# A change to a kernel

A Trainium2 kernel in raw Bass. Each change is traced through the code before it is run; then its result is given, and at the end why.

## The inputs

The reference program's inputs, by name, type and shape:

~~~text
x: float32 [32, 128, 512]
cond_1024: float32 [32, 512]
L0_cond_weight: float32 [512, 512]
L1_cond_Wx: float32 [512, 512]
L1_cond_Wh: float32 [512, 512]
L1_cond_b: float32 [512]
L2_cond_base_layer: float32 [512, 512]
L2_cond_w1: float32 [512, 512]
L2_cond_b1: float32 [512]
L2_cond_w2: float32 [512, 8192]
L2_cond_b2: float32 [8192]
L2_cond_ln_g: float32 [512]
L2_cond_ln_b: float32 [512]
L3_cond_Wx: float32 [512, 2048]
L3_cond_Wh: float32 [512, 2048]
L3_cond_b: float32 [2048]
~~~

## The kernel

This version passes the check below. Parts that the changes do not touch are left out, as marked.

~~~python
import concourse.bass as bass
from concourse import mybir
from contextlib import ExitStack
B, T, D, H, RANK = 32, 128, 512, 512, 8
P = 128
KC = D // P
STEPS = 4
TOK = STEPS * B
TILES = T // STEPS
LAG = 2
GATES = 4
GW = GATES * P
RH = RANK // 2
BH = B // 2
FB = P // KC
ZN = STEPS * BH
RING = 4
TOP = 13
WH3_TOP = 4
LEAST = 2.0 ** -30
X1_SHIFT = 5
X2_SHIFT = 6
Z_SHIFT = 23
X3_TOP = 2
X2_RING = 5
XT_RING = 4
LN_EPS = 1e-5
L0_EPS = 1e-8
def build(nc, xT, condT, cond, w0, wx1, wh1, b1T, base, hw1, hb1T, hw2, hb2, ln_g, ln_b, wx3, wh3, b3, out):
# ... lines 30 to 32 left out
    ALU = mybir.AluOpType
    ACT = mybir.ActivationFunctionType
    AX = mybir.AxisListType
    ctx = ExitStack()
    with ctx:
        def sb(name, shape, dt=fp32):
            return ctx.enter_context(nc.sbuf_tensor(name, shape, dt))
        def sem(name):
            return ctx.enter_context(nc.semaphore(name))
        def bank(name):
            return ctx.enter_context(nc.psum_tensor(name, [P, 512], fp32))
# ... lines 44 to 54 left out
        def wx3_part(part, k):
            return parts16[:, WX3_PARTS[k], part]
        def wh3_part(part, k):
            return parts16[:, WH3_PARTS[k], part]
        def wx3_staged(k):
            return big[:, WX3_STAGED[k]]
        def wh3_staged(k):
            return big[:, WH3_STAGED[k]]
# ... lines 63 to 73 left out
        dT = sb("dT", [P, KC, B])
        rows = sb("rows", [P, 4, D])
        ln_rows = rows[0:B]
        ae = ln_rows[:, 0]
        a_rows, b_rows = rows[:, 0:2], rows[:, 2:4]
        stats, moments, ln_s = ln_rows[:, 3, 0:6], ln_rows[:, 3, 8:10], ln_rows[:, 3, 12:16]
        absmax = sb("absmax", [P, 18])
# ... lines 81 to 86 left out
        s_wx3, s_wh3 = l3_scales[:, 0:1], l3_scales[:, 1:2]
        un_wh3 = sb("un_wh3", [P, 1])
        un_rnn = sb("un_rnn", [P, 1])
        sum_link = sb("sum_link", [P, 2])
        link = sb("link", [P, 2])
        x3_cap = sb("x3_cap", [P, 1])
        bounds = sb("bounds", [P, 3])
        q_scale = sb("q_scale", [P, 2])
        m_part = sb("m_part", [P, XT_RING])
        m_all = sb("m_all", [P, XT_RING])
        m_least = sb("m_least", [P, 3])
        m_exp = sb("m_exp", [P, XT_RING, 3])
        m_scale = sb("m_scale", [P, XT_RING, 3])
        m_shift = sb("m_shift", [P, 3])
        tile_p = sb("tile_p", [P, XT_RING, 2])
        tile_s = sb("tile_s", [P, TILES, 5])
        tile_g = sb("tile_g", [P, TILES, 5])
        tile_un = sb("tile_un", [P, TILES, 3])
        unused = sb("unused", [P, 1])
        d_un = sb("d_un", [P, KC, B])
        x2_ring = sb("x2_ring", [P, X2_RING, KC * TOK])
        x2T = [x2_ring[:, q].rearrange("p (k t b) -> p k t b", k=KC, t=STEPS) for q in range(X2_RING)]
        b2_sb = x2_ring[0:2 * RANK, X2_RING - 1]
        gates_ring = sb("gates_ring", [P, 2, GW])
        gates_sb = [gates_ring[:, q] for q in range(2)]
        unused16 = gates_ring[:].rearrange("p q n -> p (q n)").bitcast(fp16)
        late = sb("late", [P, KC * D])
        x3T = [late[:, TOK * KC * q:TOK * KC * (q + 1)].rearrange("p (k t b) -> p k t b", k=KC, t=STEPS) for q in range(2)]
        kept = late[:, 1024:1024 + P]
        lstm_hs = late[:, 1024 + P:1024 + P + P // 2].bitcast(fp16)
        zm = sb("zm", [P, 2, STEPS, BH])
        zm16 = sb("zm16", [P, 2, 2, STEPS * BH], fp16)
        xT_sb = [sb(f"xT_sb{q}", [P, KC, STEPS, B]) for q in range(XT_RING)]
        xsT = sb("xsT", [P, KC, STEPS, B])
        x1T = [sb(f"x1T{q}", [P, KC, STEPS, B]) for q in range(2)]
        xw1T = sb("xw1T", [P, KC, STEPS, B])
        xs16 = sb("xs16", [P, 2, KC, TOK], fp16)
        x1_16 = sb("x1_16", [P, 2, KC, TOK], fp16)
        x2_16 = sb("x2_16", [P, 2, KC, TOK], fp16)
        b3_sb = rows[:, 0]
        x3_16 = [rows[:, 1 + q].bitcast(fp16).rearrange("p (h k n) -> p h k n", h=2, k=KC) for q in range(2)]
        x3_lr = rows[:, 3]
        rnn_half = sb("rnn_half", [P, KC, B])
        rnn_pre = sb("rnn_pre", [P, KC, B])
        newton = sb("newton", [P, KC, B])
        rnn_h16 = sb("rnn_h16", [P, KC, 2, B], fp16)
        cell = sb("cell", [P, P])
        added = sb("added", [P, P])
        cell_tanh = sb("cell_tanh", [P, P])
        lstm_h = sb("lstm_h", [P, P])
        lstm_hT = sb("lstm_hT", [P, KC, B])
        lstm_h16 = sb("lstm_h16", [P, 2, KC, B], fp16)
        folded = x1T[1][:].rearrange("p k t b -> p (k t b)")
        ysq, aeT, hyperT = (x[:].rearrange("p (k b) -> p k b", b=B) for x in (added, cell_tanh, lstm_h))
        var_d, root_d, newton_d = rnn_half[:], rnn_pre[:], newton[:]
        ps_l0 = bank("ps_l0")
        ps_l1 = bank("ps_l1")
        ps_rnn = bank("ps_rnn")
        ps_z = bank("ps_z")
        ps_x3 = bank("ps_x3")
        ps_gates = [bank("ps_gates0"), bank("ps_gates1")]
        ps_lr = bank("ps_lr")
        ps_turned = [ps_x3, ps_lr]
        ps_rows = [ps_gates[0], ps_gates[1], ps_gates[0], ps_gates[1]]
        ps_b = [ps_l0, ps_l1]
        ld_cond = sem("ld_cond")
        ld_rows = sem("ld_rows")
        ld_hb1 = sem("ld_hb1")
        ld_w0 = sem("ld_w0")
        ld_wh1 = sem("ld_wh1")
        ld_wx1 = sem("ld_wx1")
        ld_w1 = sem("ld_w1")
        ld_wh3 = [sem(f"ld_wh3_{k}") for k in range(KC)]
        ld_wx3 = [sem(f"ld_wx3_{k}") for k in range(KC)]
        ld_base = sem("ld_base")
        ld_b1 = sem("ld_b1")
        ld_b2 = sem("ld_b2")
        ld_b3 = sem("ld_b3")
        ld_ring = [sem(f"ld_ring{n}") for n in range(RING)]
        ld_x = [sem(f"ld_x{q}") for q in range(XT_RING)]
        st_out = [sem("st_out0"), sem("st_out1")]
        ident_cleared = sem("ident_cleared")
        consts_ready = sem("consts_ready")
        folds_ready = sem("folds_ready")
        ys_ready = sem("ys_ready")
        dve_set = sem("dve_set")
        sq_ready = sem("sq_ready")
        dsum_parts, dsum_moved = sem("dsum_parts"), sem("dsum_moved")
        u_parts, u_moved = sem("u_parts"), sem("u_moved")
        dsum_ready = sem("dsum_ready")
        ln_var_ready = sem("ln_var_ready")
        ln_root_ready = sem("ln_root_ready")
        d_var_ready = sem("d_var_ready")
        d_root_ready = sem("d_root_ready")
        ae_ready = sem("ae_ready")
        aeT_ps = sem("aeT_ps")
        aeT_ready = sem("aeT_ready")
        u_ps = sem("u_ps")
        u_ready = sem("u_ready")
        hyper_ready = sem("hyper_ready")
        cond_max_ready = sem("cond_max_ready")
        base_ready = sem("base_ready")
        b_max_ready = sem("b_max_ready")
        a_max_ready = sem("a_max_ready")
        absmax_spread = sem("absmax_spread")
        w0_scale_ready, wx1_scale_ready = sem("w0_scale_ready"), sem("wx1_scale_ready")
        wh1_scale_ready = sem("wh1_scale_ready")
        h_scale_ready = sem("h_scale_ready")
        wx3_scale_ready, wh3_scale_ready = sem("wx3_scale_ready"), sem("wh3_scale_ready")
        a_scale_ready, base_scale_ready, b_scale_ready = sem("a_scale_ready"), sem("base_scale_ready"), sem("b_scale_ready")
        h0_hi, h0_lo = sem("h0_hi"), sem("h0_lo")
        w0_hi_ready, w0_lo_ready = sem("w0_hi_ready"), sem("w0_lo_ready")
        wx1_hi_ready, wx1_lo_ready = sem("wx1_hi_ready"), sem("wx1_lo_ready")
        wh1_hi_ready, wh1_lo_ready = sem("wh1_hi_ready"), sem("wh1_lo_ready")
        wh3_hi_ready, wh3_lo_ready = sem("wh3_hi_ready"), sem("wh3_lo_ready")
        wx3_hi_ready, wx3_lo_ready = sem("wx3_hi_ready"), sem("wx3_lo_ready")
        a_hi_ready, a_lo_ready = sem("a_hi_ready"), sem("a_lo_ready")
        b_hi_ready, b_lo_ready = sem("b_hi_ready"), sem("b_lo_ready")
        base_hi_ready, base_lo_ready = sem("base_hi_ready"), sem("base_lo_ready")
        w2_used = sem("w2_used")
        rows_ready = sem("rows_ready")
        b_ps = sem("b_ps")
        a_ps = sem("a_ps")
        m_ready = sem("m_ready")
        m_spread = sem("m_spread")
        tile_s_chain = sem("tile_s_chain")
        tile_s_ready = sem("tile_s_ready")
        tile_g_ready = sem("tile_g_ready")
        tile_un_ready = sem("tile_un_ready")
# ... lines 216 to 223 left out
        xw1_ps = sem("xw1_ps")
        xw1_ready = sem("xw1_ready")
        z_ready = sem("z_ready")
        zm_ready = sem("zm_ready")
        base_ps, lr_ps = sem("base_ps"), sem("lr_ps")
        lr_ready = sem("lr_ready")
# ... lines 230 to 249 left out
        def a_turned(n, half):
            return ps_turned[n][:].rearrange("p (c b) -> p c b", b=B)[:, :, BH * half:BH * half + BH]
        def a_part(a, n, half):
            return a[:, half, 2 * n:2 * n + 2].rearrange("p k c -> p (k c)").rearrange("p (c b) -> p c b", b=BH)
        def by_row(w):
            return w.rearrange("(k p) n -> p k n", k=KC)
        def tile_columns(w, j):
            return w.rearrange("p (k g j q) -> p j g k q", k=KC, g=GATES, q=B)[:, j]
        def by_gate(x):
            return x.rearrange("p (g k q) -> p g k q", g=GATES, q=B)
        def by_chunk(x):
            return x.rearrange("p (k q) -> p k q", q=B)
        def loaded(w):
            return w.rearrange("p (k n) -> p k n", k=KC)
        def flat(w):
            return w.rearrange("p k n -> p (k n)")
        def chunks_of(half):
            return slice(half * KC // 2, (half + 1) * KC // 2)
        def columns_of(half):
            return slice(half * KC * GW // 2, (half + 1) * KC * GW // 2)
        block = ctx.enter_context(nc.Block())
        AHEAD = STEPS * LAG
        def in_l0(i):
            return i + 1 < TILES
        def in_rnn(i):
            return i < TILES
        def in_l2(i):
            return i - LAG + 1 < TILES
        def wait(engine, sem_, value):
            if value > 0:
                engine.wait_ge(sem_, value)
        def x_landed(engine, c):
            engine.wait_ge(ld_x[c % XT_RING], 16 * (c // XT_RING + 1))
        @block.sync
        def _(sp):
            def load_weight(w, slot, landed):
                sp.dma_start(big[:, slot].rearrange("p (k n) -> p k n", k=KC), by_row(w)).then_inc(landed, 16)
            def load_x(c):
                sp.dma_start(xT_sb[c % XT_RING][:].rearrange("p k t b -> p (k t b)"),
                             xT[c].rearrange("p j t b -> p (j t b)")).then_inc(ld_x[c % XT_RING], 16)
            def load_w2(n):
                q, k = n // KC, n % KC
                sp.dma_start(ring[:, n % RING].rearrange("p (j n) -> p j n", j=RH),
                             hw2[q // 2, RH * (q % 2):RH * (q % 2 + 1), P * k:P * k + P].rearrange("j p n -> p j n"))\
                  .then_inc(ld_ring[n % RING], 16)
# ... lines 295 to 308 left out
            for n in range(RING, 2 * RING):
                sp.wait_ge(w2_used, n - RING + 1)
                load_w2(n)
            sp.dma_start(late[:].rearrange("p (k n) -> p k n", k=KC), by_row(base)).then_inc(ld_base, 16)
# ... lines 313 to 322 left out
            for n in range(2 * RING, 4 * KC):
                sp.wait_ge(w2_used, n - RING + 1)
                load_w2(n)
            for n in range(RING):
# ... lines 327 to 334 left out
            load_x(XT_RING)
            for i in range(LAG, TILES + LAG):
                a, c = i - LAG, i + XT_RING - 1
                if c < TILES:
                    sp.wait_ge(x1_ready, i)
# ... lines 340 to 346 left out
        def _(pool):
            MAX = bass.bass_isa.ReduceOp.max
# ... lines 349 to 353 left out
            def spread(columns):
                nc.gpsimd.partition_all_reduce(absmax_all[:, columns], absmax[:, columns], P, MAX)\
                  .then_inc(absmax_spread, 1)
            def spread_x(column, n):
                columns = slice(column, column + n)
                nc.gpsimd.partition_all_reduce(m_all[:, columns], m_part[:, columns], P, MAX).then_inc(m_spread, n)
            def xs(c):
                x_landed(pool, c)
                pool.wait_ge(xs_lo_ready, c)
                nc.gpsimd.tensor_tensor(xsT[:], xT_sb[c % XT_RING][:], ysT[:].unsqueeze(2).broadcast_to([P, KC, STEPS, B]),
                                        ALU.mult).then_inc(xs_ready, 1)
# ... lines 365 to 383 left out
            spread(slice(12, 16))
            pool.wait_ge(b_max_ready, 2)
            spread(slice(16, 18))
            pool.wait_ge(wh3_lo_ready, 2 * KC)
            xs(LAG + 1)
            for i in range(LAG, TILES - 2):
                pool.wait_ge(m_ready, i + 3)
                pool.wait_ge(tile_s_ready, i + 2)
# ... lines 392 to 394 left out
        def _(act):
            def high(out_, in_, scale):
                return nc.scalar.activation(out_, in_, ACT.Copy, scale=scale)
            def squares(out_, in_, column):
                return nc.scalar.activation(out_, in_, ACT.Square, accum_out=absmax[:, column:column + 1]).then_inc(sq_ready, 1)
            def unused_squares(in_, column, count):
                act.wait_ge(sq_ready, count)
                squares(unused16, in_, column)
            def w0_high(half):
                act.wait_ge(w0_scale_ready, 1)
                high(w0_hi[:, chunks_of(half)], loaded(big[:, W0_SLOT])[:, chunks_of(half)], s_w0).then_inc(w0_hi_ready, 1)
            def wx1_high(half):
                act.wait_ge(wx1_scale_ready, 1)
                high(wx1_hi[:, chunks_of(half)], loaded(big[:, WX1_SLOT])[:, chunks_of(half)], s_wx1).then_inc(wx1_hi_ready, 1)
            def wh1_high(k):
                act.wait_ge(wh1_scale_ready, 1)
                high(wh1_hi[:, k], loaded(big[:, WH1_SLOT])[:, k], s_wh1).then_inc(wh1_hi_ready, 1)
            def xs_high(c):
                act.wait_ge(tile_s_ready, c + 1)
                act.wait_ge(xs_ready, c + 1)
                wait(act, l0_ps, c)
                high(xs16[:, 0], xsT[:].rearrange("p k t b -> p k (t b)"), tile_s[:, c, 0:1]).then_inc(xs_hi_ready, 1)
            def x1_high(c):
                act.wait_ge(x1_ready, c + 1)
                wait(act, xw1_ps, c)
                high(x1_16[:, 0], x1T[c % 2][:].rearrange("p k t b -> p k (t b)"), tile_s[:, c, 1:2])\
                    .then_inc(x1_hi_ready, 1)
            def wx3_squares(k):
                act.wait_ge(ld_wx3[k], 16)
                unused_squares(wx3_staged(k), 8 + k, 3 + k)
            def wh3_squares(k):
                act.wait_ge(ld_wh3[k], 16)
                unused_squares(wh3_staged(k), 12 + k, 4 + KC + k)
            def base_squares():
                act.wait_ge(base_ready, KC)
                unused_squares(late[:], 4, 3 + KC)
            def wx3_high(k, half):
                if k == 0 and half == 0:
                    act.wait_ge(wx3_scale_ready, 1)
                    act.wait_ge(dsum_parts, 1)
                wait(act, wx3_lo_ready, 2 * k - 1)
                high(wx3_part(0, k)[:, columns_of(half)], wx3_staged(k)[:, columns_of(half)], s_wx3).then_inc(wx3_hi_ready, 1)
            def wh3_high(k, half):
                if k == 0 and half == 0:
                    act.wait_ge(wh3_scale_ready, 1)
                    act.wait_ge(wx3_lo_ready, 2 * KC)
                wait(act, wh3_lo_ready, 2 * k - 1)
                high(wh3_part(0, k)[:, columns_of(half)], wh3_staged(k)[:, columns_of(half)], s_wh3).then_inc(wh3_hi_ready, 1)
            def copy_rows(q):
                act.wait_ge(w2_used, KC * (q + 1))
                nc.scalar.activation(rows[:, q], ps_rows[q][:], ACT.Copy).then_inc(rows_ready, 1)
            def a_high():
                act.wait_ge(a_scale_ready, 1)
                for n in range(2):
                    act.wait_ge(a_ps, n + 1)
                    for half in range(2):
                        high(a_part(a_hi, n, half), a_turned(n, half), s_a).then_inc(a_hi_ready, 1)
            def base_high(half):
                act.wait_ge(base_scale_ready, 1)
                high(base_hi[:, chunks_of(half)], loaded(late[:])[:, chunks_of(half)], s_base).then_inc(base_hi_ready, 1)
            def b_high():
                act.wait_ge(b_scale_ready, 1)
                for half in range(2):
                    act.wait_ge(b_ps, half + 1)
                    high(b_hi[:, half], ps_b[half][:], s_b).then_inc(b_hi_ready, 1)
            def zm_high(a):
                act.wait_ge(zm_ready, a + 1)
                high(zm16[:, 0], zm[:].rearrange("p h t b -> p h (t b)"), 2.0 ** -Z_SHIFT).then_inc(zm_hi_ready, 1)
            def x2_high(a):
                act.wait_ge(x2_ready, a + 1)
                act.wait_ge(tile_s_ready, a + 1)
                wait(act, base_ps, a)
                high(x2_16[:, 0], x2T[a % X2_RING].rearrange("p k t b -> p k (t b)"), tile_s[:, a, 2:3])\
                    .then_inc(x2_hi_ready, 1)
            def low_rank_share(a):
                act.wait_ge(tile_un_ready, a + 1)
                act.wait_ge(lr_ps, a + 1)
                wait(act, x3_ready, a)
                high(x3_lr, ps_lr[:], tile_un[:, a, 2:3]).then_inc(lr_ready, 1)
            def x3_high(a):
                act.wait_ge(tile_g_ready, 2 * (a + 1))
                act.wait_ge(x3_ready, a + 1)
                high(x3_16[a % 2][:, 0].rearrange("p k n -> p (k n)"), x3T[a % 2].rearrange("p k t b -> p (k t b)"),
                     tile_g[:, a, 0:1]).then_inc(x3_hi_ready, 1)
            def rnn_tanh(r):
                i, s = r // STEPS, r % STEPS
                act.wait_ge(rnn_pre_ready, r + 1)
                if s == 0:
                    wait(act, x2_lo_ready, i - X2_RING + 1)
                nc.scalar.activation(x2T[i % X2_RING][:, :, s], rnn_pre[:], ACT.Tanh).then_inc(rnn_h_ready, 1)
            def rnn_high(r):
                act.wait_ge(rnn_h_ready, r + 1)
                high(rnn_h16[:, :, 0], x2T[r // STEPS % X2_RING][:, :, r % STEPS], s_h).then_inc(rnn_hi_ready, 1)
            def rnn(r):
                rnn_tanh(r)
                rnn_high(r)
            def lstm_acts(t):
                gates = gates_sb[t % 2]
                act.wait_ge(gates_ready, 2 * t + 1)
                nc.scalar.activation(gates[:, 0:2 * P], gates[:, 0:2 * P], ACT.Sigmoid).then_inc(gates_acted, 1)
                act.wait_ge(gates_ready, 2 * t + 2)
                nc.scalar.activation(gates[:, 3 * P:GW], gates[:, 3 * P:GW], ACT.Tanh).then_inc(gates_acted, 1)
                nc.scalar.activation(gates[:, 2 * P:3 * P], gates[:, 2 * P:3 * P], ACT.Sigmoid).then_inc(gates_acted, 1)
            def lstm_tanh(t):
                act.wait_ge(cell_ready, t + 1)
                nc.scalar.activation(cell_tanh[:], cell[:], ACT.Tanh).then_inc(cell_tanh_ready, 1)
            def lstm(t):
                lstm_acts(t)
                lstm_tanh(t)
# ... lines 504 to 518 left out
            act.wait_ge(aeT_ps, 1)
            nc.scalar.activation(aeT, ps_z[:, 0:P].rearrange("p (k b) -> p k b", b=B), ACT.Copy).then_inc(aeT_ready, 1)
            xs_high(0)
            w0_high(1)
# ... lines 523 to 526 left out
            act.wait_ge(dsum_ready, 1)
            nc.scalar.activation(folded, ps_z[:], ACT.Copy).then_inc(u_moved, 1)
            act.wait_ge(ld_wh1, 16)
            unused_squares(big[:, WH1_SLOT], 3, 2)
# ... lines 531 to 590 left out
            x2_high(1)
            xs_high(LAG + 1)
            for i in range(LAG, TILES):
                a1, c, t, r = i - LAG + 1, i + 1, STEPS * (i - LAG), STEPS * i
                lstm_acts(t)
                rnn(r)
# ... lines 597 to 610 left out
                if in_l0(i + 1):
                    xs_high(c + 1)
            for t in range(T - LAG * STEPS, T):
                lstm(t)
                if t % STEPS == 0 and t < T - STEPS:
# ... lines 616 to 620 left out
        def _(dve):
            links = [0]
            def linked(ins):
                links[0] += 1
                ins.then_inc(dve_set, 1)
                dve.wait_ge(dve_set, links[0])
            def exponents(out_, in_):
                return nc.vector.tensor_scalar(out_.bitcast(i32), in_.bitcast(i32), 0x7F800000, None, ALU.bitwise_and)
            def over_power(out_, in_, top):
                return nc.vector.tensor_scalar(out_.bitcast(i32), in_.bitcast(i32), -1.0, float((127 + 127 + top) << 23),
                                               ALU.mult, ALU.add)
            def half_exponents(x):
                linked(nc.vector.tensor_scalar(x.bitcast(i32), x.bitcast(i32), 0.5, float(127 << 22), ALU.mult, ALU.add))
                linked(exponents(x, x))
            def low(out_, in_, scale, hi):
                return nc.vector.scalar_tensor_tensor(out_, in_, scale, hi, ALU.mult, ALU.subtract)
            def magnitude(column, x):
                return nc.vector.tensor_reduce(absmax[:, column:column + 1], x, AX.X, ALU.max, apply_absolute_value=True)
            def x_magnitude(c, column):
                x_landed(dve, c)
                nc.vector.tensor_reduce(m_part[:, column:column + 1], xT_sb[c % XT_RING][:].rearrange("p k t b -> p (k t b)"),
                                        AX.X, ALU.max, apply_absolute_value=True).then_inc(m_ready, 1)
            def xs(c):
                x_landed(dve, c)
                wait(dve, xs_lo_ready, c)
                nc.vector.tensor_tensor(xsT[:], xT_sb[c % XT_RING][:], ysT[:].unsqueeze(2).broadcast_to([P, KC, STEPS, B]),
                                        ALU.mult).then_inc(xs_ready, 1)
# ... lines 648 to 663 left out
            def tile_undo(c, n, column):
                cols = slice(column, column + n)
                dve.wait_ge(tile_s_ready, c + n)
                linked(nc.vector.tensor_tensor(tile_p[:, cols], tile_s[:, c:c + n, 0:2],
                                               scales[:, 1:3].unsqueeze(1).broadcast_to([P, n, 2]), ALU.mult))
                linked(over_power(tile_s[:, c:c + n, 3:5], tile_p[:, cols], 0))
            def w0_low(half):
                dve.wait_ge(w0_hi_ready, half + 1)
                low(flat(w0_lo[:, chunks_of(half)]), flat(loaded(big[:, W0_SLOT])[:, chunks_of(half)]), s_w0,
                    flat(w0_hi[:, chunks_of(half)])).then_inc(w0_lo_ready, 1)
            def wx1_low(half):
                dve.wait_ge(wx1_hi_ready, half + 1)
                low(flat(wx1_lo[:, chunks_of(half)]), flat(loaded(big[:, WX1_SLOT])[:, chunks_of(half)]), s_wx1,
                    flat(wx1_hi[:, chunks_of(half)])).then_inc(wx1_lo_ready, 1)
            def wh1_low(k):
                dve.wait_ge(wh1_hi_ready, k + 1)
                low(wh1_lo[:, k], loaded(big[:, WH1_SLOT])[:, k], s_wh1, wh1_hi[:, k]).then_inc(wh1_lo_ready, 1)
            def xs_low(c):
                dve.wait_ge(xs_hi_ready, c + 1)
                low(xs16[:, 1], xsT[:].rearrange("p k t b -> p k (t b)"), tile_s[:, c, 0:1], xs16[:, 0])\
                    .then_inc(xs_lo_ready, 1)
            def x1(c):
                linked(nc.vector.tensor_scalar(d_un[:], dT[:], tile_s[:, c, 3:4], None, ALU.mult))
                wait(dve, x2_ready, c - 1)
                dve.wait_ge(l0_ps, c + 1)
                nc.vector.tensor_tensor(x1T[c % 2][:], ps_l0[:].rearrange("p (k t b) -> p k t b", t=STEPS, b=B),
                                        d_un[:].unsqueeze(2).broadcast_to([P, KC, STEPS, B]), ALU.mult)\
                  .then_inc(l0_scaled, 1)
                dve.wait_ge(l0_scaled, c + 1)
                nc.vector.tensor_tensor(x1T[c % 2][:], x1T[c % 2][:], xT_sb[c % XT_RING][:], ALU.add).then_inc(x1_ready, 1)
            def x1_low(c):
                dve.wait_ge(x1_hi_ready, c + 1)
                low(x1_16[:, 1], x1T[c % 2][:].rearrange("p k t b -> p k (t b)"), tile_s[:, c, 1:2], x1_16[:, 0])\
                    .then_inc(x1_lo_ready, 1)
            def xw1(c):
                dve.wait_ge(xw1_ps, c + 1)
                nc.vector.scalar_tensor_tensor(xw1T[:].rearrange("p k t b -> p k (t b)"),
                                               ps_l1[:].rearrange("p (k n) -> p k n", k=KC), tile_s[:, c, 4:5],
                                               b1T_sb[:].unsqueeze(2).broadcast_to([P, KC, TOK]), ALU.mult, ALU.add)\
                  .then_inc(xw1_ready, 1)
            def rnn_sums(r):
                i, s = r // STEPS, r % STEPS
                dve.wait_ge(rnn_ps, r + 1)
                if s == 0:
                    dve.wait_ge(xw1_ready, i + 1)
                sums = ps_rnn[:, 0:2 * P].rearrange("p (k h b) -> p k h b", h=2, b=B)
                nc.vector.scalar_tensor_tensor(rnn_half[:], sums[:, :, 1], un_rnn[:], xw1T[:, :, s],
# ... lines 711 to 714 left out
            def rnn_out(r):
                i, s = r // STEPS, r % STEPS
                dve.wait_ge(rnn_hi_ready, r + 1)
                nc.vector.scalar_tensor_tensor(rnn_h16[:, :, 1], x2T[i % X2_RING][:, :, s], s_h, rnn_h16[:, :, 0],
                                               ALU.mult, ALU.subtract).then_inc(rnn_lo_ready, 1)
            def x2(i):
                dve.wait_ge(rnn_lo_ready, STEPS * (i + 1))
                nc.vector.tensor_tensor(x2T[i % X2_RING], x2T[i % X2_RING], x1T[i % 2][:], ALU.add).then_inc(x2_ready, 1)
            def l3_scale(n, columns, top):
                linked(nc.vector.tensor_reduce(l3_exps[:, n:n + 1], absmax_all[:, columns], AX.X, ALU.max))
                linked(nc.vector.tensor_scalar(l3_exps[:, n:n + 1], l3_exps[:, n:n + 1], LEAST ** 2, None, ALU.max))
                linked(exponents(l3_exps[:, n:n + 1], l3_exps[:, n:n + 1]))
                half_exponents(l3_exps[:, n:n + 1])
                return over_power(l3_scales[:, n:n + 1], l3_exps[:, n:n + 1], top)
            def wx3_scale():
                dve.wait_ge(absmax_spread, 5)
                l3_scale(0, slice(8, 12), TOP).then_inc(wx3_scale_ready, 1)
            def wx3_low(k, half):
                dve.wait_ge(wx3_hi_ready, 2 * k + half + 1)
                if half == 0:
                    wait(dve, wx3_lo_ready, 2 * k)
                low(wx3_part(1, k)[:, columns_of(half)], wx3_staged(k)[:, columns_of(half)], s_wx3,
                    wx3_part(0, k)[:, columns_of(half)]).then_inc(wx3_lo_ready, 1)
            def wh3_scale():
                dve.wait_ge(absmax_spread, 8)
                l3_scale(1, slice(12, 16), WH3_TOP).then_inc(wh3_scale_ready, 1)
                dve.wait_ge(wh3_scale_ready, 1)
                dve.wait_ge(wx3_scale_ready, 1)
                linked(over_power(un_wh3[:], s_wh3, 0))
                linked(nc.vector.tensor_tensor(link[:, 0:1], s_wx3, un_wh3[:], ALU.mult))
                linked(nc.vector.tensor_copy(link[:, 1:2], s_wx3))
                linked(over_power(x3_cap[:], link[:, 0:1], 0))
                linked(nc.vector.tensor_tensor(x3_cap[:], x3_cap[:], s_h, ALU.mult))
            def wh3_low(k, half):
                dve.wait_ge(wh3_hi_ready, 2 * k + half + 1)
                if half == 0:
                    wait(dve, wh3_lo_ready, 2 * k)
                low(wh3_part(1, k)[:, columns_of(half)], wh3_staged(k)[:, columns_of(half)], s_wh3,
                    wh3_part(0, k)[:, columns_of(half)]).then_inc(wh3_lo_ready, 1)
            def a_magnitude():
                dve.wait_ge(rows_ready, 2)
                magnitude(6, a_rows.rearrange("p h n -> p (h n)")).then_inc(a_max_ready, 1)
            def a_scale():
                dve.wait_ge(absmax_spread, 6)
                linked(nc.vector.tensor_scalar(exps[:, 6:7], absmax_all[:, 6:7], LEAST, None, ALU.max))
                nc.vector.tensor_scalar(bounds[:, 1:2], exps[:, 6:7], float(D * RANK), None, ALU.mult)
                linked(exponents(exps[:, 6:7], exps[:, 6:7]))
                over_power(s_a, exps[:, 6:7], TOP).then_inc(a_scale_ready, 1)
            def a_low():
                for n in range(2):
                    dve.wait_ge(a_hi_ready, 2 * n + 2)
                    for half in range(2):
                        low(a_part(a_lo, n, half), a_turned(n, half), s_a, a_part(a_hi, n, half)).then_inc(a_lo_ready, 1)
            def base_diagonal():
                dve.wait_ge(ld_base, 16)
                for k in range(KC):
                    own = late[:, D * k + P * k:D * k + P * k + P]
                    nc.vector.scalar_tensor_tensor(own, ident[:], 2.0, own, ALU.mult, ALU.add).then_inc(base_ready, 1)
            def base_scale():
                dve.wait_ge(absmax_spread, 7)
                linked(nc.vector.tensor_scalar(exps[:, 4:5], absmax_all[:, 4:5], LEAST ** 2, None, ALU.max))
                linked(exponents(exps[:, 4:5], exps[:, 4:5]))
                half_exponents(exps[:, 4:5])
                over_power(s_base, exps[:, 4:5], TOP).then_inc(base_scale_ready, 1)
                nc.vector.tensor_scalar(bounds[:, 0:1], exps[:, 4:5], 2.0 * KC ** 0.5 * P, None, ALU.mult)
            def base_low(half):
                dve.wait_ge(base_hi_ready, half + 1)
                low(flat(base_lo[:, chunks_of(half)]), flat(loaded(late[:])[:, chunks_of(half)]), s_base,
                    flat(base_hi[:, chunks_of(half)])).then_inc(base_lo_ready, 1)
            def b_magnitude(q):
                dve.wait_ge(rows_ready, q + 1)
                magnitude(14 + q, rows[:, q]).then_inc(b_max_ready, 1)
            def b_scale():
                dve.wait_ge(absmax_spread, 9)
                linked(nc.vector.tensor_reduce(exps[:, 5:6], absmax_all[:, 16:18], AX.X, ALU.max))
                linked(nc.vector.tensor_scalar(exps[:, 8:9], exps[:, 5:6], LEAST, None, ALU.max))
                linked(exponents(exps[:, 8:9], exps[:, 8:9]))
                over_power(s_b, exps[:, 8:9], TOP).then_inc(b_scale_ready, 1)
            def x3_bound():
                nc.vector.tensor_scalar(bounds[:, 2:3], exps[:, 5:6], bounds[:, 1:2], bounds[:, 0:1], ALU.mult, ALU.add)\
                  .then_inc(dve_set, 1)
                links[0] += 1
                dve.wait_ge(b_scale_ready, 1)
                nc.vector.tensor_copy(sum_link[:, 0:1], s_base)
                nc.vector.scalar_tensor_tensor(sum_link[:, 1:2], s_a, 2.0 ** -Z_SHIFT, s_b, ALU.mult, ALU.mult)
                dve.wait_ge(dve_set, links[0])
                linked(exponents(q_scale[:, 0:1], bounds[:, 2:3]))
                linked(over_power(q_scale[:, 1:2], q_scale[:, 0:1], X3_TOP))
            def gate_scales(a):
                nc.vector.tensor_scalar(tile_g[:, a, 0:1], tile_s[:, a, 2:3], q_scale[:, 1:2], x3_cap[:], ALU.mult, ALU.min)\
                  .then_inc(tile_g_ready, 1)
                nc.vector.tensor_tensor(tile_g[:, a, 3:5], tile_s[:, a, 2:3].broadcast_to([P, 2]), sum_link[:], ALU.mult)
                dve.wait_ge(tile_g_ready, 2 * a + 1)
                nc.vector.tensor_tensor(tile_g[:, a, 1:3], tile_g[:, a, 0:1].broadcast_to([P, 2]), link[:], ALU.mult)\
                  .then_inc(tile_g_ready, 1)
                dve.wait_ge(tile_g_ready, 2 * a + 2)
                over_power(tile_un[:, a], tile_g[:, a, 2:5], 0).then_inc(tile_un_ready, 1)
            def b_low():
                for half in range(2):
                    dve.wait_ge(b_hi_ready, half + 1)
                    low(b_lo[:, half], ps_b[half][:], s_b, b_hi[:, half]).then_inc(b_lo_ready, 1)
            def x2_low(a):
                dve.wait_ge(x2_hi_ready, a + 1)
                low(x2_16[:, 1], x2T[a % X2_RING].rearrange("p k t b -> p k (t b)"), tile_s[:, a, 2:3], x2_16[:, 0])\
                    .then_inc(x2_lo_ready, 1)
            def mask_z(a):
                dve.wait_ge(z_ready, a + 1)
                nc.vector.tensor_tensor(zm[:].rearrange("p h t b -> p (h t) b"),
                                        ps_z[:, 0:TOK].rearrange("p (n b) -> p n b", b=BH),
                                        same_b[:].unsqueeze(1).broadcast_to([P, 2 * STEPS, BH]), ALU.mult)\
                  .then_inc(zm_ready, 1)
            def zm_low(a):
                dve.wait_ge(zm_hi_ready, a + 1)
                low(zm16[:, 1], zm[:].rearrange("p h t b -> p h (t b)"), 2.0 ** -Z_SHIFT, zm16[:, 0]).then_inc(zm_lo_ready, 1)
            def x3_first(a):
                dve.wait_ge(tile_un_ready, a + 1)
                wait(dve, st_out[a % 2], 16 * (a // 2))
                dve.wait_ge(base_ps, a + 1)
                dve.wait_ge(lr_ready, a + 1)
                nc.vector.scalar_tensor_tensor(x3T[a % 2].rearrange("p k t b -> p (k t b)"), ps_x3[:], tile_un[:, a, 1:2], x3_lr,
                                               ALU.mult, ALU.add).then_inc(x3_ready, 1)
            def x3_low(a):
                dve.wait_ge(x3_hi_ready, a + 1)
                low(x3_16[a % 2][:, 1].rearrange("p k n -> p (k n)"), x3T[a % 2].rearrange("p k t b -> p (k t b)"),
                    tile_g[:, a, 0:1], x3_16[a % 2][:, 0].rearrange("p k n -> p (k n)")).then_inc(x3_lo_ready, 1)
            def lstm_sums(t):
                a, gates = t // STEPS, gates_sb[t % 2]
                dve.wait_ge(gates_ps, t + 1)
                dve.wait_ge(tile_un_ready, a + 1)
                for half in (slice(0, 2 * P), slice(2 * P, GW)):
                    nc.vector.scalar_tensor_tensor(gates[:, half], ps_gates[t % 2][:, half], tile_un[:, a, 0:1],
                                                   b3_sb[:, half], ALU.mult, ALU.add).then_inc(gates_ready, 1)
            def lstm_cell(t):
                gates = gates_sb[t % 2]
                dve.wait_ge(gates_acted, 3 * t + 1)
                nc.vector.tensor_tensor(kept, gates[:, P:2 * P], cell[:], ALU.mult)
# ... lines 851 to 867 left out
            def lstm_gates(t):
                lstm_sums(t)
                lstm_cell(t)
                lstm_turned(t)
# ... lines 872 to 890 left out
            nc.vector.tensor_scalar(ysT[:], condT_sb[:], float(D) ** -0.5, None, ALU.mult).then_inc(ys_ready, 1)
            magnitude(0, condT_sb[:].rearrange("p k b -> p (k b)")).then_inc(cond_max_ready, 1)
            dve.wait_ge(ys_ready, 1)
            nc.vector.tensor_tensor(ysq, ysT[:], ysT[:], ALU.mult).then_inc(ys_ready, 1)
# ... lines 895 to 934 left out
            dve.wait_ge(ld_hb1, 16)
            nc.vector.tensor_tensor(hyperT, ps_l1[:, 0:P].rearrange("p (k b) -> p k b", b=B),
                                    hb1T_sb[:].unsqueeze(2).broadcast_to([P, KC, B]), ALU.add).then_inc(u_ready, 1)
            wx1_low(0)
# ... lines 939 to 943 left out
            linked(over_power(un_rnn[:], un_rnn[:], 0))
            wx1_low(1)
            x1(0)
            wh1_low(0)
            x_magnitude(1, 1)
            xs(1)
            x_magnitude(2, 2)
            x_magnitude(3, 3)
            x1_low(0)
            tile_scales(1, XT_RING - 1, 1)
            wh1_low(1)
            xs_low(1)
            wh1_low(2)
            xs(2)
            wh1_low(3)
            dve.wait_ge(ld_b1, 16)
            xw1(0)
            tile_undo(1, XT_RING - 1, 1)
            x1(1)
            rnn_sums(0)
            wx3_scale()
            x1_low(1)
            rnn_out(0)
            wx3_low(0, 0)
            rnn_sums(1)
            wx3_low(0, 1)
            rnn_out(1)
            wx3_low(1, 0)
            wx3_low(1, 1)
            rnn_sums(2)
            base_diagonal()
            wx3_low(2, 0)
            rnn_out(2)
            a_magnitude()
            xs_low(2)
            rnn_sums(3)
            a_scale()
            base_scale()
            rnn_out(3)
            x2(0)
            xw1(1)
            rnn_sums(4)
            x1(2)
            a_low()
            rnn_out(4)
            x2_low(0)
            wx3_low(2, 1)
            x1_low(2)
            wx3_low(3, 0)
            rnn_sums(5)
            wx3_low(3, 1)
            rnn_out(5)
            base_low(0)
            rnn_sums(6)
            wh3_scale()
            rnn_out(6)
            mask_z(0)
            base_low(1)
            rnn_sums(7)
            b_magnitude(2)
            zm_low(0)
            wh3_low(0, 0)
            rnn_out(7)
            wh3_low(0, 1)
            xw1(2)
            x2(1)
            wh3_low(1, 0)
            wh3_low(1, 1)
            wh3_low(2, 0)
            b_magnitude(3)
            b_scale()
            x3_bound()
            b_low()
            gate_scales(0)
            wh3_low(2, 1)
            x3_first(0)
            x3_low(0)
            wh3_low(3, 0)
            wh3_low(3, 1)
            dve.wait_ge(lstm_hi_ready, 1)
            low(lstm_h16[:, 1], condT_sb[:], tile_g[:, 0, 1:2], lstm_h16[:, 0]).then_inc(lstm_lo_ready, 1)
            x2_low(1)
            gate_scales(1)
            dve.wait_ge(ld_b3, 16 * KC * GATES)
            dve.wait_ge(sq_ready, 4 + 2 * KC)
            xs_low(LAG + 1)
            for i in range(LAG, TILES):
                a1, c, t, r = i - LAG + 1, i + 1, STEPS * (i - LAG), STEPS * i
                lstm_sums(t)
                rnn_sums(r)
                lstm_cell(t)
                lstm_turned(t)
                rnn_out(r)
                mask_z(a1)
                zm_low(a1)
                lstm_out(t)
                if in_l0(i):
                    x1(c)
                rnn_sums(r + 1)
                if in_l0(i):
                    x1_low(c)
                rnn_out(r + 1)
                if i == LAG:
                    x_magnitude(LAG + 2, 0)
                lstm_gates(t + 1)
                lstm_out(t + 1)
                if i + 2 < TILES:
                    tile_scales(i + 2, 1, 0)
                    tile_undo(i + 2, 1, 0)
                gate_scales(i)
                lstm_sums(t + 2)
                rnn_sums(r + 2)
                lstm_cell(t + 2)
                lstm_turned(t + 2)
                rnn_out(r + 2)
                lstm_out(t + 2)
                x3_first(a1)
                x3_low(a1)
                rnn_sums(r + 3)
                if in_l0(i):
                    xw1(c)
                rnn_out(r + 3)
                lstm_gates(t + 3)
                lstm_out(t + 3)
                x2(i)
                x2_low(i)
                if in_l0(i + 1):
                    xs_low(c + 1)
                if i + 3 < TILES:
                    dve.wait_ge(m_spread, i + 3)
                    x_magnitude(i + 3, 0)
            for t in range(T - LAG * STEPS, T):
                lstm_gates(t)
                lstm_out(t)
                if t % STEPS == 0 and t < T - STEPS:
                    mask_z(TILES - 1)
                    zm_low(TILES - 1)
                if t % STEPS == 1 and t < T - STEPS:
                    x3_first(TILES - 1)
                    x3_low(TILES - 1)
        @block.tensor
        def _(pe):
            def folded_parts(psum, xT_, w):
                for k in range(KC):
                    last = nc.tensor.matmul(psum[B * k:B * k + B, :], xT_[:, k], w[:, k], start=True, stop=True,
                                            tile_position=(0, B * k))
                return last
            def unfolded(psum, chunk):
                for k in range(KC):
                    last = nc.tensor.matmul(psum[:, B * k:B * k + B], chunk(k), fold[:], start=True, stop=True)
                return last
            def w2_unit(n):
                q, k = n // KC, n % KC
                if n == 0:
                    pe.wait_ge(hyper_ready, 1)
                    pe.wait_ge(ld_b2, 16)
                if k == 0 and q >= 2:
                    pe.wait_ge(rows_ready, q - 1)
                if k == 0:
                    for j in range(RH):
                        at = RANK * (q // 2) + RH * (q % 2) + j
                        nc.tensor.matmul(ps_rows[q][B * j:B * j + B, :], ident[0:2 * RANK, at:at + 1].broadcast_to([2 * RANK, B]),
                                         b2_sb, start=True, stop=False, tile_position=(0, B * j))
                pe.wait_ge(ld_ring[n % RING], 16 * (n // RING + 1))
                for j in range(RH):
                    last = nc.tensor.matmul(ps_rows[q][B * j:B * j + B, :], hyperT[:, k], ring[:, n % RING, D * j:D * j + D],
                                            start=False, stop=(k == KC - 1), tile_position=(0, B * j))
                last.then_inc(w2_used, 1)
            def turn_a():
                pe.wait_ge(rows_ready, 2)
                for n in range(2):
                    for k in range(2):
                        for q in range(2):
                            at = P * (2 * k + q)
                            last = nc.tensor.transpose(ps_turned[n][:, at:at + P], a_rows[:, q, P * (2 * n + k):P * (2 * n + k) + P], ident[:])
                    last.then_inc(a_ps, 1)
            def move_b():
                pe.wait_ge(rows_ready, 4)
                pe.wait_ge(l0_scaled, LAG + 1)
                pe.wait_ge(xw1_ready, LAG + 1)
                for half in range(2):
                    for q in range(2):
                        at = BH * RH * q
                        last = nc.tensor.matmul(ps_b[half][at:at + BH * RH, :], half_ident[:, half], b_rows[:, q],
                                                start=True, stop=True, tile_position=(0, at))
                    last.then_inc(b_ps, 1)
            def split_product(psum, w_parts, x_parts):
                (w_hi, w_lo), (x_hi, x_lo) = w_parts, x_parts
                triples = [(w, x) for ws, xs_ in ((w_hi, x_hi), (w_hi, x_lo), (w_lo, x_hi)) for w, x in zip(ws, xs_)]
                for n, (w, x) in enumerate(triples):
                    last = nc.tensor.matmul(psum, w, x, start=(n == 0), stop=(n == len(triples) - 1))
                return last
            def chunks(w, oc):
                return [w[:, k, P * oc:P * oc + P] for k in range(KC)]
            def dense(psum, w_hi, w_lo, x16, outs):
                for oc in outs:
                    last = split_product(psum[:, TOK * oc:TOK * oc + TOK], (chunks(w_hi, oc), chunks(w_lo, oc)),
                                         [[x16[:, part, k] for k in range(KC)] for part in range(2)])
                return last
            def of_half(x, half):
                return x.rearrange("p (t b) -> p t b", t=STEPS)[:, :, BH * half:BH * half + BH]
            def l0(c):
                pe.wait_ge(xs_lo_ready, c + 1)
                wait(pe, l0_scaled, c)
                dense(ps_l0, w0_hi, w0_lo, xs16, range(KC)).then_inc(l0_ps, 1)
            def l1(c):
                pe.wait_ge(x1_lo_ready, c + 1)
                wait(pe, xw1_ready, c)
                dense(ps_l1, wx1_hi, wx1_lo, x1_16, range(KC)).then_inc(xw1_ps, 1)
            def z(a):
                pe.wait_ge(x2_lo_ready, a + 1)
                wait(pe, zm_ready, a)
                for half in range(2):
                    last = split_product(ps_z[:, ZN * half:ZN * half + ZN],
                                         [[w[:, half, k] for k in range(KC)] for w in (a_hi, a_lo)],
                                         [[of_half(x2_16[:, part, k], half) for k in range(KC)] for part in range(2)])
                last.then_inc(z_ready, 1)
            def x3_base(a, outs):
                if outs[0] == 0:
                    wait(pe, x3_ready, a)
                last = dense(ps_x3, base_hi, base_lo, x2_16, outs)
                if outs[-1] == KC - 1:
                    last.then_inc(base_ps, 1)
            def x3_low_rank(a):
                pe.wait_ge(zm_lo_ready, a + 1)
                wait(pe, lr_ready, a)
                for oc in range(KC):
                    for half in range(2):
                        last = split_product(of_half(ps_lr[:, TOK * oc:TOK * oc + TOK], half),
                                             [[w[:, half, P * oc:P * oc + P]] for w in (b_hi, b_lo)],
                                             [[zm16[:, part, half]] for part in range(2)])
                last.then_inc(lr_ps, 1)
            def gates_x(t):
                x16, at = x3_16[t // STEPS % 2], B * (t % STEPS)
                if t % STEPS == 0:
                    pe.wait_ge(x3_hi_ready, t // STEPS + 1)
                wait(pe, gates_ready, 2 * (t - 1))
                for n, (part, w_part) in enumerate(((0, 0), (0, 1), (1, 0))):
                    if t % STEPS == 0 and part == 1:
                        pe.wait_ge(x3_lo_ready, t // STEPS + 1)
                    for k in range(KC):
                        for j in range(KC):
                            nc.tensor.matmul(by_gate(ps_gates[t % 2][B * j:B * j + B, :]), x16[:, part, k, at:at + B],
                                             tile_columns(wx3_part(w_part, k), j), start=(n == 0 and k == 0), stop=False,
                                             tile_position=(0, B * j))
# ... lines 1189 to 1196 left out
            def lstm(t):
                pe.wait_ge(lstm_hi_ready, t + 1)
                gates_h(t, ((0, 0), (0, 1)), False)
                pe.wait_ge(lstm_lo_ready, t + 1)
                gates_h(t, ((1, 0),), True).then_inc(gates_ps, 1)
            def rnn(r):
                wait(pe, rnn_lo_ready, r)
                for oc in range(KC):
                    at = 2 * B * oc
                    for k in range(KC):
                        nc.tensor.matmul(ps_rnn[:, at:at + 2 * B], wh1_hi[:, k, P * oc:P * oc + P],
                                         rnn_h16[:, k].rearrange("p h b -> p (h b)"), start=(k == 0), stop=False)
                    for k in range(KC):
                        last = nc.tensor.matmul(ps_rnn[:, at:at + B], wh1_lo[:, k, P * oc:P * oc + P], rnn_h16[:, k, 0],
                                                start=False, stop=(k == KC - 1))
                last.then_inc(rnn_ps, 1)
            pe.wait_ge(consts_ready, 2)
            pe.wait_ge(folds_ready, 3)
            pe.wait_ge(ys_ready, 2)
            pe.wait_ge(sq_ready, 1)
            folded_parts(ps_x3, ysq, w0_sq).then_inc(dsum_parts, 1)
            pe.wait_ge(ae_ready, 1)
            for k in range(KC):
                last = nc.tensor.transpose(ps_z[:, B * k:B * k + B], ae[:, P * k:P * k + P], ident[0:B, 0:B])
            last.then_inc(aeT_ps, 1)
            pe.wait_ge(dsum_moved, 1)
            unfolded(ps_rnn, lambda k: folded[:, P * k:P * k + P]).then_inc(dsum_ready, 1)
            pe.wait_ge(ld_w1, 16)
            pe.wait_ge(aeT_ready, 1)
            folded_parts(ps_z, aeT, w1_sb).then_inc(u_parts, 1)
            pe.wait_ge(u_moved, 1)
            unfolded(ps_l1, lambda k: folded[:, P * k:P * k + P]).then_inc(u_ps, 1)
            pe.wait_ge(w0_lo_ready, 2)
            l0(0)
            w2_unit(0)
            w2_unit(1)
            w2_unit(2)
            w2_unit(3)
            pe.wait_ge(wx1_lo_ready, 2)
            l1(0)
            l0(1)
            pe.wait_ge(wh1_lo_ready, KC)
            pe.wait_ge(h0_lo, 1)
            rnn(0)
            w2_unit(4)
            rnn(1)
            w2_unit(5)
            w2_unit(6)
            rnn(2)
            w2_unit(7)
            l1(1)
            turn_a()
            rnn(3)
            l0(2)
            rnn(4)
            w2_unit(8)
            rnn(5)
            w2_unit(9)
            rnn(6)
            w2_unit(10)
            pe.wait_ge(a_lo_ready, 4)
            z(0)
            w2_unit(11)
            rnn(7)
            l1(2)
            w2_unit(12)
            w2_unit(13)
            w2_unit(14)
            pe.wait_ge(base_lo_ready, 2)
            x3_base(0, (0, 1))
            w2_unit(15)
            move_b()
            x3_base(0, (2, 3))
            pe.wait_ge(b_lo_ready, 2)
            x3_low_rank(0)
            pe.wait_ge(wx3_lo_ready, 2 * KC)
            gates_x(0)
            gates_x(1)
            pe.wait_ge(wh3_lo_ready, 2 * KC)
            for i in range(LAG, TILES):
                a1, c, t, r = i - LAG + 1, i + 1, STEPS * (i - LAG), STEPS * i
                lstm(t)
                rnn(r)
                z(a1)
                if in_l0(i):
                    l0(c)
                x3_base(a1, (0, 1))
                rnn(r + 1)
                lstm(t + 1)
                gates_x(t + 2)
                gates_x(t + 3)
                lstm(t + 2)
                rnn(r + 2)
                x3_base(a1, (2, 3))
                x3_low_rank(a1)
                if in_l0(i):
                    l1(c)
                rnn(r + 3)
                lstm(t + 3)
                gates_x(t + 4)
                if in_rnn(i + 1):
                    gates_x(t + 5)
            for t in range(T - LAG * STEPS, T):
                lstm(t)
                if t + 1 < T:
                    gates_x(t + 1)
                if t % STEPS == 0 and t < T - STEPS:
                    z(TILES - 1)
                    x3_base(TILES - 1, (0, 1))
                if t % STEPS == 1 and t < T - STEPS:
                    x3_base(TILES - 1, (2, 3))
                    x3_low_rank(TILES - 1)
def kernel(**inputs):
    import numpy as np
    import concourse.bacc as bacc
    from concourse.bass_utils import run_bass_kernel_spmd
    a = {k: np.asarray(v) for k, v in inputs.items()}
    feature_major = (TILES, STEPS, B, KC, P)
    def gates_by_chunk(w):
        return w.reshape(-1, GATES, KC, P).transpose(0, 2, 1, 3).reshape(w.shape[0] if w.ndim > 1 else KC, -1)
    arrays = {
        "xT": a["x"].transpose(1, 0, 2).reshape(feature_major).transpose(0, 4, 3, 1, 2),
        "condT": a["cond_1024"].reshape(B, KC, P).transpose(2, 1, 0),
        "cond": a["cond_1024"],
        "w0": a["L0_cond_weight"],
        "wx1": a["L1_cond_Wx"], "wh1": a["L1_cond_Wh"], "b1T": a["L1_cond_b"].reshape(KC, P).T,
        "base": a["L2_cond_base_layer"],
        "hw1": a["L2_cond_w1"], "hb1T": a["L2_cond_b1"].reshape(KC, P).T,
        "hw2": a["L2_cond_w2"].reshape(-1, 2, D, RANK).transpose(1, 3, 0, 2),
        "hb2": a["L2_cond_b2"].reshape(2, D, RANK).transpose(0, 2, 1),
        "ln_g": a["L2_cond_ln_g"], "ln_b": a["L2_cond_ln_b"],
        "wx3": gates_by_chunk(a["L3_cond_Wx"]), "wh3": gates_by_chunk(a["L3_cond_Wh"]),
        "b3": gates_by_chunk(a["L3_cond_b"]),
    }
    nc = bacc.Bacc("TRN2", target_bir_lowering=False, num_devices=1)
    fed, args = {}, []
    for name, v in arrays.items():
        v = np.ascontiguousarray(v)
        fed[f"in_{name}"] = v
        args.append(nc.dram_tensor(f"in_{name}", v.shape, mybir.dt.from_np(v.dtype), kind="ExternalInput").ap())
    out = nc.dram_tensor("outT", (TILES, P, KC, STEPS, B), mybir.dt.float32, kind="ExternalOutput").ap()
# ... lines 1338 to 1342 left out
~~~

## The check

Each version is built for the chip and then run in the instruction-level simulator with its race detector on. The run must end, and the outputs must be finite and agree with the reference within bounds. A version can fail by a data race, a semaphore race, a deadlock, NaN or inf, wrong values, a read of memory that it has not written, or a refusal by the build. The simulator fills memory that was never written with NaN and refuses most reads of bytes that still belong to an earlier tile.

## Change 1, to the kernel above

~~~diff
--- before.py
+++ after.py
@@ -782,8 +782,8 @@
                 low(flat(base_lo[:, chunks_of(half)]), flat(loaded(late[:])[:, chunks_of(half)]), s_base,
                     flat(base_hi[:, chunks_of(half)])).then_inc(base_lo_ready, 1)
             def b_magnitude(q):
-                dve.wait_ge(rows_ready, q + 1)
-                magnitude(14 + q, rows[:, q]).then_inc(b_max_ready, 1)
+                dve.wait_ge(w2_used, KC * (q + 1))
+                magnitude(14 + q, ps_rows[q][:]).then_inc(b_max_ready, 1)
             def b_scale():
                 dve.wait_ge(absmax_spread, 9)
                 linked(nc.vector.tensor_reduce(exps[:, 5:6], absmax_all[:, 16:18], AX.X, ALU.max))
~~~

### Trace

1. One hunk, in `b_magnitude(q)`, called with q = 2 and q = 3.
 - The wait goes from `rows_ready` ≥ q+1 to `w2_used` ≥ `KC * (q + 1)`, so from 3 and 4 to 12 and 16.
 - The operand goes from SBUF `rows[:, q]` to PSUM `ps_rows[q][:]`, which is `ps_gates[0]` for q = 2 and `ps_gates[1]` for q = 3. The result column 14+q (16, 17) and `b_max_ready` stay.

2. Is the operand legal? `tensor_reduce` has one tensor input, fp32 [128, 512], one full bank. The Trainium skill allows VectorE one PSUM tensor input, read at element alignment. The output stays in SBUF `absmax`. This closes.

3. Is the data complete at the new wait? `w2_unit(n)` ends with `last.then_inc(w2_used, 1)`, with units issued in the order 0 to 15. Unit 11 (q = 2, k = 3) brings 12; unit 15 brings 16. Its matmuls fill partitions B*j to B*j+B for j = 0..3, all 128. Matmuls complete in program order, and the increment is attached to the last one, so the sums are whole. `copy_rows` applies `ACT.Copy` with no scale, so the maximum has the same value as before.

4. Can a later matmul overwrite the bank before the reduce is done? Bank `ps_gates[0]` is next started by `gates_x(0)`, which waits `x3_hi_ready` ≥ 1. That needs `x3_ready` from `x3_first(0)`, issued on VectorE after `b_scale`, whose first line waits `absmax_spread` ≥ 9. The ninth spread follows `pool.wait_ge(b_max_ready, 2)`. Both reduces are therefore complete. `gates_x(1)` on `ps_gates[1]` follows on the same queue. This closes by the `b_max_ready` chain.

5. Does anything depend on the removed `rows_ready` wait? `move_b` still has `pe.wait_ge(rows_ready, 4)` before reading `b_rows`. Reuse of `rows[:, 3]` by `low_rank_share(0)` needs `lr_ps`, after `move_b`. `x3_high(0)` writes into `rows[:, 1]`, needing `x3_ready` 1, behind the low-rank product. These close.

6. Can the wait hang? `b_magnitude(2)` follows `rnn_sums(7)`, which waits `rnn_ps` ≥ 8. PE issues `w2_unit(11)` before `rnn(7)`, so 12 is already reached. For q = 3, `w2_unit(15)` needs `base_lo_ready` 2 and earlier work; `base_low(1)` is before `b_magnitude(2)` on VectorE. PE's `l1(2)` before unit 12 needs `x1_low(2)` and `xw1(1)`, both earlier. The old wait also depended on the same units through `copy_rows`. No new cycle.

7. Who else touches the bank at that time? `copy_rows(q)` on ScalarE is:
 - `act.wait_ge(w2_used, KC * (q + 1))`
 - `nc.scalar.activation(rows[:, q], ps_rows[q][:], ACT.Copy)`
 It has the identical condition and reads the identical bank, all four quadrants. Formerly VectorE waited for `rows_ready`, the increment of that copy, and read SBUF. Now one increment of `w2_used` releases both engines. For q = 3, the sixteenth increment can start a 512-column copy and a 512-column reduce together on `ps_gates[1]`.

8. Are two reads harmless? The Trainium skill says that any two of TensorE, ScalarE and VectorE on the same bank and quadrant at once raise `PSUM_COLLISION`, ScalarE reads against VectorE reads included, and readers mostly get wrong data. Printed code elsewhere separates such reads: `a_low` waits `a_hi_ready` ≥ `2 * n + 2` before reading either half of `ps_turned[n]`.

9. Does another edge order the copy and the reduce? VectorE's preceding ScalarE waits are `rnn_hi_ready` 7 and `base_hi_ready` 2 for q = 2, and `wh3_hi_ready` 5 (in `wh3_low(2, 0)`) for q = 3. None is `copy_rows`' own signal; they would order it only if that copy stood earlier in ScalarE's queue. Those ScalarE lines are left out. In the other direction, `copy_rows` waits on nothing that the reduce signals. No printed line closes this for both calls.

10. Weighing: values, write-after-read and waits hold. The open fault is the unordered read of one bank by ScalarE and VectorE, released by the same semaphore value. Its residual doubt lies in the unseen ScalarE order and in whether the detector counts two reads. The forecast is a PSUM bank conflict on `ps_gates[0]` or `ps_gates[1]`, met at the first `b_magnitude` whose copy is not ordered with it.

Verdict before the run: it fails with a data race (chance of passing: 27 in 100).

### Result

The version failed with a data race.

~~~text
PsumBankConflict: PSUM bank conflict (core 0): DVE READ(ps_gates0) and the earlier Activation READ(ps_gates0) both use PSUM bank 5, partitions 0-31, and nothing orders them: the earlier instruction is Activation instruction #71 and engine DVE is only synchronized with Activation instructions through #70.
Prior Instruction I-607 : ACT Activation wait:S[w2_used]>=12 out=[dt.float32@rows_set+1024:[[2048, 128], [1, 512]]] in=[dt.float32@ps_gates0_set:[[512, 128], [1, 512]], 0, 1, 0] func=ActivationFunctionType.Copy  update:S[rows_ready]++1
Current Instruction I-2994 : DVE TensorReduce wait:S[w2_used]>=12 out=[dt.float32@absmax_set+16:[[18, 128], [1, 1]]] in=[dt.float32@ps_gates0_set:[[512, 128], [1, 512]]] op=AluOpType.max axis=AxisListType.X apply_absolute_value=True  update:S[b_max_ready]++1
~~~

## Trying a fix

Steps 7 and 9 found it: both `w2_used` ≥ 12 waits release Activation #71 and the VectorE reduce onto `ps_gates0`, with VectorE synchronized only through #70. The PSUM read must follow `copy_rows(q)`. Waiting for `rows_ready` ≥ q + 1 supplies that for both calls.

~~~diff
--- before.py
+++ after.py
@@ -783,5 +783,5 @@
                     flat(base_hi[:, chunks_of(half)])).then_inc(base_lo_ready, 1)
             def b_magnitude(q):
-                dve.wait_ge(w2_used, KC * (q + 1))
+                dve.wait_ge(rows_ready, q + 1)
                 magnitude(14 + q, ps_rows[q][:]).then_inc(b_max_ready, 1)
             def b_scale():
~~~

The magnitudes still come from PSUM, but counts 3 and 4 of `rows_ready` now put each reduce after its own bank's copy and, through that copy, after the matmuls. These waits are the kernel's original ones, so they add no cycle. The new risk is a later matmul meeting the longer bank use; `gates_x(0)` stands behind both reduces through `b_max_ready`, `absmax_spread` ≥ 9 and `x3_hi_ready`. Little doubt remains. Chance of passing: 94 in 100.

The patched version passed the check.

The run confirms the order for both calls in the simulator; it was not run on a chip. The calls of `copy_rows` stand in left-out lines, so that counts 3 and 4 of `rows_ready` belong to q = 2 and q = 3 cannot be read from the printed code; the passing run bears it out. The patch cures the fault: each reduce still reads `ps_rows[q][:]`, now behind the copy of the same bank. It gives up the change's earlier release at `w2_used`, so copy and reduce cannot overlap, which one shared bank forbids anyway. No other printed place needs the same mending.

## Why change 1 failed

The deciding rule is on the Trainium skill's page on PSUM and in the message: two engines may not use one PSUM bank and quadrant unordered, reads against reads included. Before the change, `rows_ready` ≥ q + 1 put the reduce behind the copy, and its operand `rows[:, q]` lay in SBUF. A chip is exposed too if the two accesses overlap in time, which was not run.

The trace in hindsight. The forecast was right. Step 7 decided it, with step 8 giving the rule. Recounted: `KC * (q + 1)` gives 12 and 16; the ninth spread is `spread(slice(16, 18))`, after `b_max_ready` 2.

Step 9 left open the ScalarE order, whose lines are left out; the message settles it for q = 2. The doubt in step 10 about whether two reads count is settled as well. The failing run stopped at the first pair, so it says nothing of q = 3 on `ps_gates[1]`. The patched version keeps the PSUM operand and passes, which bears out steps 2 and 4: the operand is legal, and the later matmuls on those banks stay behind the reduces.

To carry over. When a VectorE read is moved from an SBUF copy back to the PSUM bank it was copied from, check that a wait still orders it against the copy, in one direction or the other, because two engines reading one bank and quadrant unordered conflict even though neither writes.
